# A change to a kernel

A Trainium2 kernel in Tile for eight cores. Each change is traced through the code before it is run; then its result is given, and at the end why.

## The inputs

From the reference program:

~~~python
kernel_name = 'mk_decoder_postln_d1_seqx_r4_2f5ab5'
~~~

The reference program's inputs, by name, type and shape, before any split over the cores:

~~~text
x: bfloat16 [8, 256, 256]
ctx_1024: bfloat16 [8, 256, 256]
L0_attn_Wq: bfloat16 [256, 256]
L0_attn_Wk: bfloat16 [256, 256]
L0_attn_Wv: bfloat16 [256, 256]
L0_attn_Wf: bfloat16 [256, 256]
L0_attn_g_norm_w: bfloat16 [64]
L0_attn_Wo: bfloat16 [256, 256]
L0_xattn_W_Q: bfloat16 [16, 256, 16]
L0_xattn_W_K: bfloat16 [16, 256, 16]
L0_xattn_W_V: bfloat16 [16, 256, 16]
L0_xattn_g_w: bfloat16 [256, 256]
L0_xattn_g_b: bfloat16 [256]
L0_xattn_out_w: bfloat16 [256, 256]
L0_xattn_out_b: bfloat16 [256]
L0_ffn_w1: bfloat16 [256, 1024]
L0_ffn_b1: bfloat16 [1024]
L0_ffn_w2: bfloat16 [1024, 256]
L0_ffn_b2: bfloat16 [256]
~~~

## The kernel

This version passes the check below.

~~~python
import numpy as np
import ml_dtypes
from concourse.libnrt import PhysicalAddress, logical_to_physical_core_id
from concourse.replica_groups import get_dma_mask_from_physical
from concourse import mybir
BF = mybir.dt.bfloat16
F32 = mybir.dt.float32
AF = mybir.ActivationFunctionType
OP = mybir.AluOpType
AX = mybir.AxisListType
ID, DM, TRI = 0, 128, 512
NA = 640
CCAT, M64, BO64, BO16, BDM, ONE, EK = 0, 384, 448, 576, 704, 832, 960
NB = 1472
def input_shard_spec():
    b = (("core_a", "core_b", "hbm"), None, None)
    return {"x": b, "ctx_1024": b}
def _consts():
    a = np.zeros((128, NA), np.float32)
    c = np.zeros((128, NB), np.float32)
    i = np.arange(128)
    eye = np.eye(128, dtype=np.float32)
    ci, co = eye - 1.0 / 256, np.full((128, 128), -1.0 / 256, np.float32)
    a[:, ID:ID + 128] = eye
    le = (i[:, None] <= i[None, :]).astype(np.float32)
    half = (i[:, None] <= 63).astype(np.float32)
    d = [half - le, 1.0 - le, np.broadcast_to(half, (128, 128))]
    a[:, DM:DM + 384] = np.concatenate(d, 1) / 8.0
    a[:, TRI:TRI + 128] = le
    c[:, CCAT:CCAT + 384] = np.concatenate([ci, co, ci], 1)
    c[:, M64:M64 + 64] = ((i[:, None] % 64) <= np.arange(64)[None, :])
    c[:, BO64:BO64 + 128] = (i[:, None] // 64 == i[None, :] // 64) / 64.0
    c[:, BO16:BO16 + 128] = (i[:, None] // 16 == i[None, :] // 16) / 16.0
    c[:, BDM:BDM + 128] = (i[:, None] // 16 == i[None, :] // 16)
    c[:, ONE:ONE + 128] = 1.0 / 256
    dd = np.arange(256)
    c[:, EK:EK + 256] = (dd[None, :] == 2 * i[:, None])
    c[:, EK + 256:EK + 512] = (dd[None, :] == 2 * i[:, None] + 1)
    return a.astype(ml_dtypes.bfloat16), c.astype(ml_dtypes.bfloat16)
def _rope():
    p = np.arange(128)
    t = np.arange(256, dtype=np.float64)
    gam = 1.0 - np.exp(np.linspace(np.log(1.0 / 32.0), np.log(1.0 / 512.0), 16))
    base = (np.arange(0, 16, 2) + 0.4 * 16) / (1.4 * 16)
    inv = 1.0 / 10000.0 ** (np.arange(8) / 8.0)
    out = np.zeros((128, 4, 2, 256))
    for g in range(2):
        h = g * 8 + p // 16
        e = p % 16
        f = e // 2
        sgn = np.where(e % 2 == 0, -1.0, 1.0)
        ang = t[None, :] * inv[f][:, None]
        sc = base[f][:, None] ** ((t[None, :] - 128) / 512.0)
        dec = gam[h][:, None] ** (t[None, :] - 128)
        out[:, 0, g] = np.cos(ang) * sc * dec
        out[:, 1, g] = np.sin(ang) * sc * dec * sgn[:, None]
        out[:, 2, g] = np.cos(ang) / sc / dec
        out[:, 3, g] = np.sin(ang) / sc / dec * sgn[:, None]
    return out.reshape(128, 2048).astype(np.float32).astype(ml_dtypes.bfloat16)
def kernel(tc, ins, outs):
    nc = tc.nc
    out = outs[0]
    V, S, P, T = nc.vector, nc.scalar, nc.gpsimd, nc.tensor
    ca, cb = _consts()
    adram = nc.inline_tensor(ca, name="kconsta")
    bdram = nc.inline_tensor(cb, name="kconstb")
    rdram = nc.inline_tensor(_rope(), name="krope")
    with tc.sbuf_pool(name="sb", bufs=1) as sb, tc.psum_pool(name="ps", bufs=1) as ps:
        def tl(shape, dt, name):
            return sb.tile(shape, dt, name=name, tag=name)
        tags = {0: ("A", 3), 1: ("B", 3), 2: ("C", 2)}
        def pt(q, shape, dt=F32):
            tag, n = tags[q]
            return ps.tile(shape, dt, name="bk" + tag, tag=tag, bufs=n)
        def mm(o, l, r, st=True, sp=True, **kw):
            return T.matmul(o, l, r, start=st, stop=sp, **kw)
        def act(o, i, f, **kw):
            return S.activation(o, i, f, **kw)
        def tt(o, a, b, op, e=None):
            return (e or V).tensor_tensor(o, a, b, op)
        def after(late, *early):
            for e in early:
                tc.add_manual_dep(
                    late.ins, e.ins.name,
                    mybir.DependencyInfo(mybir.DependencyClass.NoSync, mybir.DependencyReason.DATA),
                    reason="activation table order")
        l_silu = S.preload_act_table(AF.Silu)
        def wload(eng, key, name, n=256):
            w = tl([128, 2, n], BF, name)
            eng.dma_start(out=w[:], in_=ins[key].rearrange("(p k) n -> p k n", k=2))
            return w
        Y = nc.sync
        wz = tl([128, 512], BF, "wz")
        V.memset(wz[:], 0.0)
        every = [tl([128, 7, 256], BF, f"every{c}") for c in range(2)]
        for e in every:
            V.memset(e[:], 0.0)
        x_sb = tl([128, 2, 256], BF, "x_sb")
        Y.dma_start(out=x_sb[:], in_=ins["x"].rearrange("o (a p) d -> p (o a) d", p=128))
        cA = tl([128, NA], BF, "cA")
        S.dma_start(out=cA[:], in_=adram[:, :])
        Wq = wload(Y, "L0_attn_Wq", "Wq")
        Wk = wload(S, "L0_attn_Wk", "Wk")
        Wf = wload(Y, "L0_attn_Wf", "Wf")
        ctx_sb = tl([128, 2, 256], BF, "ctx_sb")
        S.dma_start(out=ctx_sb[:], in_=ins["ctx_1024"].rearrange("o (a p) d -> p (o a) d", p=128))
        def hload(eng, key, name):
            w = tl([128, 16, 2, 16], BF, name)
            eng.dma_start(out=w[:].rearrange("p h k e -> p h (k e)"), in_=ins[key].rearrange("h (p k) e -> p h (k e)", k=2))
            return w
        Xk0 = hload(Y, "L0_xattn_W_K", "Xk0")
        rope = tl([128, 4, 2, 256], BF, "rope")
        rview = rdram.rearrange("p (a g t) -> p a g t", a=4, g=2)
        Y.dma_start(out=rope[:, 2:4], in_=rview[:, 2:4])
        Xv = hload(Y, "L0_xattn_W_V", "Xv")
        Wv = wload(Y, "L0_attn_Wv", "Wv")
        cB = tl([128, NB], BF, "cB")
        Y.dma_start(out=cB[:], in_=bdram[:, :])
        Wo = tl([128, 2, 256], BF, "Wo")
        Y.dma_start(out=Wo[:], in_=ins["L0_attn_Wo"].rearrange("(a p) n -> p a n", p=128))
        Xq0 = hload(Y, "L0_xattn_W_Q", "Xq0")
        Y.dma_start(out=rope[:, 0:2], in_=rview[:, 0:2])
        gw = tl([128, 2, 256], BF, "gw")
        Y.dma_start(out=gw[:], in_=ins["L0_xattn_g_w"].rearrange("(a p) n -> p a n", p=128))
        ow = wload(Y, "L0_xattn_out_w", "ow")
        w1 = wload(Y, "L0_ffn_w1", "w1", 1024)
        w2 = tl([128, 8, 256], BF, "w2")
        Y.dma_start(out=w2[:], in_=ins["L0_ffn_w2"].rearrange("(a p) n -> p a n", p=128))
        ones = tl([128, 128], BF, "ones")
        P.memset(ones[:], 1.0)
        ident = cA[:, ID:ID + 128]
        tri = cA[:, TRI:TRI + 128]
        m64 = cB[:, M64:M64 + 64]
        bo64 = cB[:, BO64:BO64 + 128]
        bo16 = cB[:, BO16:BO16 + 128]
        bdm = cB[:, BDM:BDM + 128]
        one = cB[:, ONE:ONE + 128]
        def cmat(k, k2):
            return cB[:, CCAT:CCAT + 128] if k == k2 else cB[:, CCAT + 128:CCAT + 256]
        def transposed(src, o, s, q, eng=None):
            p = pt(q, [128, 2, 128], BF)
            for k in range(2):
                T.transpose(p[:, k], src[:, s, k::2], ident)
            return V.tensor_copy(o[:, :, s * 128:(s + 1) * 128], p[:])
        C = range(2)
        TS = [slice(c * 128, (c + 1) * 128) for c in C]
        eng = mybir.EngineType
        def ordered(w, name):
            r = tl([128, 2, 16, 16], BF, name)
            P.tensor_copy(r[:], w[:].rearrange("p h k e -> p k h e"))
            return r
        def swapped(w, name):
            r = tl([128, 2, 16, 16], BF, name)
            a = w[:].rearrange("p h k (i two) -> p k h i two", two=2)
            b = r[:].rearrange("p k h (i two) -> p k h i two", two=2)
            for k in range(2):
                P.tensor_copy(b[:, k, :, :, 0], a[:, k, :, :, 1])
                P.tensor_copy(b[:, k, :, :, 1], a[:, k, :, :, 0])
            return r
        G = {}
        xT = tl([128, 2, 256], BF, "xT")
        cT = tl([128, 2, 256], BF, "cT")
        rows = tl([128, 1792], BF, "rows")
        gn = tl([128, 1], BF, "gn")
        obc = tl([128, 2], BF, "obc")
        vps = [tl([128, 2, 8, 2, 16], BF, f"vp{s}") for s in C]
        gnf = tl([128, 1], F32, "gnf")
        wm = tl([128, 2, 128], F32, "wm")
        Xvc = tl([128, 2, 16, 16], BF, "Xvc")
        kh = tl([128, 2, 256], BF, "kh")
        kht = tl([128, 2, 256], BF, "kht")
        def prep_dma():
            for q in range(2):
                P.dma_start(out=gn[q * 64:(q + 1) * 64, :], in_=ins["L0_attn_g_norm_w"].rearrange("(p o) -> p o", o=1))
            P.memset(rows[:], 0.0)
            for key, lo, hi in (("L0_xattn_g_b", 0, 256), ("L0_ffn_b2", 512, 768), ("L0_ffn_b1", 768, 1792)):
                P.dma_start(out=rows[0:1, lo:hi], in_=ins[key].rearrange("(o n) -> o n", o=1))
            P.dma_start(out=obc[:], in_=ins["L0_xattn_out_b"].rearrange("(p k) -> p k", k=2))
        def prep_k():
            G["Xk"] = ordered(Xk0, "Xk")
            G["Xks"] = swapped(Xk0, "Xks")
        def prep_v():
            xvt = tl([128, 16, 2, 8], F32, "xvt")
            tt(xvt[:], Xv[:, :, :, 0:8], Xv[:, :, :, 8:16], OP.add, P)
            for n in (4, 2, 1):
                tt(xvt[:, :, :, 0:n], xvt[:, :, :, 0:n], xvt[:, :, :, n:2 * n], OP.add, P)
            P.tensor_scalar(xvt[:, :, :, 0:1], xvt[:, :, :, 0:1], 1.0 / 16, None, OP.mult)
            for k in range(2):
                tt(Xvc[:, k], Xv[:, :, k], xvt[:, :, k, 0:1].broadcast_to([128, 16, 16]), OP.subtract, P)
            for s in C:
                P.memset(vps[s][:], 0.0)
        def prep_o():
            P.tensor_copy(gnf[:], gn[:])
            tt(wm[:], Wo[:, :, 0:128], Wo[:, :, 128:256], OP.add, P)
            h = 64
            while h:
                tt(wm[..., 0:h], wm[..., 0:h], wm[..., h:2 * h], OP.add, P)
                h //= 2
            P.tensor_scalar(wm[..., 0:1], wm[..., 0:1], 1.0 / 256, None, OP.mult)
        def prep_q():
            G["Xq"] = ordered(Xq0, "Xq")
            G["Xqs"] = swapped(Xq0, "Xqs")
        def transposed(src, o, s, q):
            p = pt(q, [128, 2, 128], BF)
            for k in range(2):
                T.transpose(p[:, k], src[:, s, k::2], ident)
            V.tensor_copy(o[:, :, s * 128:(s + 1) * 128], p[:])
        def side_k(j):
            p = pt(2, [128, 2, 256])
            wv = G["Xk" if j == 0 else "Xks"][:].rearrange("p k h e -> p k (h e)")
            for g in range(2):
                for k in range(2):
                    mm(p[:, g], wv[:, k, g * 128:(g + 1) * 128], cT[:, k], k == 0, k == 1)
            tt((kh if j == 0 else kht)[:], p[:], rope[:, 2 + j], OP.mult)
        def side_kadd():
            tt(kh[:], kh[:], kht[:], OP.add)
        kpar = [tl([128, 2, 256], BF, f"kp{j}") for j in range(2)]
        def side_kp():
            par = tl([128, 2], F32, "par")
            V.tensor_reduce(
                par[:], cB[:, BDM:BDM + 128].rearrange("p (r two e) -> p two r e", two=2, e=16)[:, :, :, 0], AX.X, OP.add)
            for j in range(2):
                V.tensor_scalar(kpar[j][:], kh[:], par[:, j:j + 1], None, OP.mult)
        vv = [tl([128, 256], BF, f"xv{s}") for s in C]
        kN = tl([128, 2, 256], BF, "kN")
        def side_v(s):
            p = pt(2, [128, 256])
            for k in range(2):
                mm(p[:], cT[:, k, TS[s]], Xvc[:, k].rearrange("p h e -> p (h e)"), k == 0, k == 1)
            act(vv[s][:], p[:], AF.Copy)
            pr = vv[s][:].rearrange("p (r two e) -> p r two e", two=2, e=16)
            for j in range(2):
                P.tensor_copy(vps[s][:, j, :, j], pr[:, :, j])
        def side_kn(s):
            pk = pt(2, [128, 2, 128], BF)
            for g in range(2):
                T.transpose(pk[:, g], kh[:, g, TS[s]], ident)
            act(kN[:, s], pk[:].rearrange("p g e -> p (g e)"), AF.Copy)
        stt = [None] * 4
        def side_state(c):
            p = pt(2, [128, 2, 128])
            for g in range(2):
                gs = slice(g * 128, (g + 1) * 128)
                n = (c + 1) // 2
                for s in range(n):
                    r = slice(0, 64) if (s + 1) * 2 > c else slice(0, 128)
                    mm(p[:, g], kN[r, s, gs], vv[s][r, gs], s == 0, s == n - 1)
            st = stt[c] = tl([128, 2, 128], BF, f"st{c}")
            tt(st[:], p[:], bdm.unsqueeze(1).broadcast_to([128, 2, 128]), OP.mult)
        Woc = tl([128, 2, 256], BF, "Woc")
        def side_wo():
            for hp in range(2):
                V.tensor_scalar(Woc[:, hp], Wo[:, hp], wm[:, hp, 0:1], gnf[:], OP.subtract, OP.mult)
        gwT = tl([128, 2, 256], BF, "gwT")
        owT = tl([128, 2, 256], BF, "owT")
        def side_gw():
            p = pt(2, [128, 2, 2, 128], BF)
            for k in range(2):
                for g in range(2):
                    T.transpose(p[:, k, g], gw[:, g, k::2], ident)
            act(gwT[:], p[:].rearrange("p k g d -> p k (g d)"), AF.Copy)
        def side_ow():
            p = pt(2, [128, 2, 256])
            for g in range(2):
                for k in range(2):
                    mm(p[:, g], ow[:, k, g * 128:(g + 1) * 128], cB[:, CCAT + 128 * k:CCAT + 128 * k + 256], k == 0, k == 1)
            act(owT[:], p[:], AF.Copy)
        def side_ob():
            p = pt(2, [128, 256])
            for k in range(2):
                mm(p[0:1], obc[:, k:k + 1], cB[:, CCAT + 128 * k:CCAT + 128 * k + 256], k == 0, k == 1)
            act(rows[0:1, 256:512], p[0:1], AF.Copy)
        qk, v_, f8, s_, aa, zf = ([None] * 2 for _ in range(6))
        A_, X_, E_, St, StT, sc, U_, L_, Z_, Pp, PT, s2 = ([None] * 2 for _ in range(12))
        o_, sq_, ss_, r_, on_, y_, x1, x2 = ([None] * 2 for _ in range(8))
        qh, qt, gate, zc, pg, sims, rt, rb, rg, hT, mv_, rs_, pr_ = ([None] * 2 for _ in range(13))
        zq_ = [None] * 2
        def m_qk(c):
            zq = zq_[c]
            for j, W in enumerate((Wq, Wk)):
                for hp in range(2):
                    for k in range(2):
                        mm(zq[:, 2 * j + hp], W[:, k, hp * 128:(hp + 1) * 128], xT[:, k, TS[c]], k == 0, k == 1)
            qk[c] = tl([128, 4, 128], BF, f"qk{c}")
            act(qk[c][:].rearrange("p a t -> p (a t)"), zq[:].rearrange("p a t -> p (a t)"), AF.Silu)
        def m_z(c):
            z = zf[c] = pt(c, [128, 256])
            for k in range(2):
                mm(z[:], xT[:, k, TS[c]], Wf[:, k, :], k == 0, k == 1)
            aa[c] = tl([128, 256], F32, f"fa{c}")
            act(aa[c][:], z[:], AF.Abs)
        def m_f1(c):
            act(aa[c][:], aa[c][:], AF.Exp, scale=-1.0)
        def m_f2(c):
            act(aa[c][:], aa[c][:], AF.Ln, bias=1.0)
            f8[c] = tl([128, 256], BF, f"f8{c}")
            V.scalar_tensor_tensor(f8[c][:], zf[c][:], 0.0, aa[c][:], OP.min, OP.subtract)
        def m_ge(c):
            ge = tl([128, 256], F32, f"ge{c}")
            act(ge[:], f8[c][:], AF.Exp, scale=0.125)
            s_[c] = tl([128, 256], F32, f"s{c}")
            V.tensor_scalar(s_[c][:], ge[:], -1.0, 1.0, OP.mult, OP.add)
        def dmat(i):
            return cA[:, DM + 128 * i:DM + 128 * (i + 1)]
        def m_A(c):
            A = A_[c] = pt(c, [128, c + 1, 256])
            if c == 0:
                mm(A[:, 0], dmat(0), f8[0][:])
            else:
                mm(A[:, 1], dmat(0), f8[1][:])
                mm(A[:, 0], dmat(1), f8[0][:], True, False)
                mm(A[:, 0], dmat(2), f8[1][:], False, True)
        def m_X(c):
            X = X_[c] = tl([128, c + 1, 256], F32, f"X{c}")
            act(X[:], A_[c][:], AF.Exp)
        def m_E(c):
            E = E_[c] = tl([128, 256], F32, f"E{c}")
            act(E[:], A_[c][:, c], AF.Exp, scale=-1.0)
        def m_St(c):
            W = St[c] = tl([128, c + 1, 256], BF, f"St{c}")
            for j in range(c + 1):
                tt(W[:, j], X_[c][:, j], s_[j][:], OP.mult)
        def m_v(c):
            pv = pt(c, [128, 256])
            for k in range(2):
                mm(pv[:], xT[:, k, TS[c]], Wv[:, k, :], k == 0, k == 1)
            v_[c] = tl([128, 256], BF, f"v{c}")
            act(v_[c][:], pv[:], AF.Copy)
        def m_StT(c):
            p = pt(c, [128, 2 * (c + 1), 128], BF)
            for j in range(c + 1):
                for hp in range(2):
                    T.transpose(p[:, 2 * j + hp], St[c][:, j, hp * 128:(hp + 1) * 128], ident)
            WT = StT[c] = tl([128, 2 * (c + 1), 128], BF, f"StT{c}")
            act(WT[:], p[:], AF.Copy)
        def scores_mm(c, par, lhs, rhs):
            pr = slice(par * 64, par * 64 + 64)
            p = pt(c, [128, 2, c + 1, 128])
            for hp in range(2):
                for j in range(c + 1):
                    mm(p[:, hp, j], lhs(j, hp)[pr], rhs(hp)[pr])
            return p
        def scores_out(c, par, p, scale, name):
            r = [tl([128, 2, 128], BF, f"{name}{c}{par}{j}") for j in range(c + 1)]
            if c == 1:
                act(r[0][:], p[:, :, 0], AF.Copy, scale=scale)
            V.scalar_tensor_tensor(
                r[c][:], p[:, :, c], scale, tri.unsqueeze(1).broadcast_to([128, 2, 128]), OP.mult, OP.mult)
            return r
        def m_sc(c):
            ps_ = [scores_mm(c, par, lambda j, hp: qk[j][:, 2 + hp], lambda hp: qk[c][:, hp]) for par in range(2)]
            sc[c] = [scores_out(c, par, ps_[par], 0.125, "sc") for par in range(2)]
        def m_U(c):
            U = U_[c] = pt(c, [128, 256])
            for h in range(4):
                hp, par = h // 2, h % 2
                for j in range(c + 1):
                    mm(U[:, h * 64:(h + 1) * 64], sc[c][par][j][:, hp], St[c][:, j, h * 64:(h + 1) * 64], j == 0, j == c)
        def m_L(c):
            L = L_[c] = tl([128, 256], F32, f"L{c}")
            tt(L[:], U_[c][:], E_[c][:], OP.mult)
        def m_max(c):
            Z_[c] = tl([128, 4], F32, f"mx{c}")
            V.tensor_reduce(Z_[c][:], L_[c][:].rearrange("p (h m) -> p h m", h=4), AX.X, OP.max)
        def m_sub(c):
            L4 = L_[c][:].rearrange("p (h m) -> p h m", h=4)
            tt(L4, L4, Z_[c][:].unsqueeze(2).broadcast_to([128, 4, 64]), OP.subtract)
        def m_exp(c):
            act(L_[c][:], L_[c][:], AF.Exp)
        def m_P(c):
            Pp[c] = tl([128, 256], BF, f"Pt{c}")
            tt(Pp[c][:], L_[c][:], E_[c][:], OP.mult)
        def m_PT(c):
            p = pt(c, [128, 2, 128], BF)
            for hp in range(2):
                T.transpose(p[:, hp], Pp[c][:, hp * 128:(hp + 1) * 128], ident)
            PT[c] = tl([128, 2, 128], BF, f"PT{c}")
            act(PT[c][:], p[:], AF.Copy)
        def m_Z(c):
            Z = tl([128, 4], F32, f"Z{c}")
            V.tensor_reduce(Z[:], L_[c][:].rearrange("p (h m) -> p h m", h=4), AX.X, OP.add)
            V.scalar_tensor_tensor(Z[:], Z[:], 1e-5, Z[:], OP.mult, OP.mult)
            zhl = tl([128, 2, 4], BF, f"zhl{c}")
            P.tensor_copy(zhl[:, 0], Z[:])
            tt(zhl[:, 1], Z[:], zhl[:, 0], OP.subtract, P)
            Z_[c] = tl([128, 2, 4, 64], BF, f"Z2{c}")
            P.tensor_copy(Z_[c][:], zhl[:].unsqueeze(3).broadcast_to([128, 2, 4, 64]))
        def m_s2mm(c):
            s2[c] = [scores_mm(c, par, lambda j, hp: StT[c][:, 2 * j + hp], lambda hp: PT[c][:, hp]) for par in range(2)]
        def m_s2(c):
            s2[c] = [scores_out(c, par, s2[c][par], 1.0, "s2") for par in range(2)]
        def m_o(c):
            o = o_[c] = pt(c, [128, 2, 128])
            for par in range(2):
                for hp in range(2):
                    h = 2 * hp + par
                    for j in range(c + 1):
                        mm(o[par * 64:par * 64 + 64, hp], v_[j][:, h * 64:(h + 1) * 64], s2[c][par][j][:, hp], j == 0, j == c)
            sq_[c] = tl([128, 256], BF, f"osq{c}")
            act(sq_[c][:], o[:].rearrange("p a t -> p (a t)"), AF.Square)
        def m_Zmm(c):
            ss_[c] = pt(c, [128, 256])
            for hp in range(2):
                hs = slice(hp * 128, hp * 128 + 128)
                for n in range(2):
                    mm(ss_[c][:, hs], Z_[c][:, n, 2 * hp:2 * hp + 2].rearrange("p a v -> p (a v)"), ident, hp == 0 and n == 0, False)
        def m_ss(c):
            for hp in range(2):
                hs = slice(hp * 128, hp * 128 + 128)
                mm(ss_[c][:, hs], bo64, sq_[c][:, hs], False, hp == 1)
            r_[c] = tl([128, 256], F32, f"or{c}")
            act(r_[c][:], ss_[c][:], AF.Ln)
        def m_rexp(c):
            act(r_[c][:], r_[c][:], AF.Exp, scale=-0.5)
            on_[c] = tl([128, 2, 128], BF, f"on{c}")
            tt(on_[c][:].rearrange("p a t -> p (a t)"), o_[c][:].rearrange("p a t -> p (a t)"), r_[c][:], OP.mult)
        def m_yx(c):
            y = y_[c] = pt(c, [128, 2, 128])
            for k in range(2):
                for k2 in range(2):
                    mm(y[:, k], cmat(k, k2), xT[:, k2, TS[c]], k == 0 and k2 == 0, False)
        def m_y1(c):
            for k in range(2):
                for hp in range(2):
                    mm(y_[c][:, k], Woc[:, hp, k::2], on_[c][:, hp], False, k == 1 and hp == 1)
        def n_sq(c, name):
            sq_[c] = tl([128, 2, 128], BF, f"{name}sq{c}")
            act(sq_[c][:], y_[c][:], AF.Square)
        def n_var(c, name):
            var = pt(c, [128, 128])
            for k in range(2):
                mm(var[:], one, sq_[c][:, k], k == 0, k == 1)
            r_[c] = tl([128, 128], F32, f"{name}r{c}")
            act(r_[c][:], var[:], AF.Ln, bias=1e-5)
        def n_out(c, name):
            act(r_[c][:], r_[c][:], AF.Exp, scale=-0.5)
            o = tl([128, 2, 128], BF, f"{name}o{c}")
            tt(o[:], y_[c][:], r_[c][:].unsqueeze(1).broadcast_to([128, 2, 128]), OP.mult)
            return o
        def m_q(c):
            qh[c] = tl([128, 2, 128], BF, f"qh{c}")
            qt[c] = tl([128, 2, 128], BF, f"qt{c}")
            for j, ww in enumerate((G["Xq"], G["Xqs"])):
                p = pt(c, [128, 2, 128])
                wv = ww[:].rearrange("p k h e -> p k (h e)")
                for g in range(2):
                    for k in range(2):
                        mm(p[:, g], wv[:, k, g * 128:(g + 1) * 128], x1[c][:, k], k == 0, k == 1)
                tt((qh if j == 0 else qt)[c][:], p[:], rope[:, j, :, TS[c]], OP.mult)
        def m_gmm(c):
            p = pg[c] = pt(c, [128, 2, 128])
            for g in range(2):
                mm(p[:, g], rows[:, g * 128:(g + 1) * 128], ones[:], True, False)
                for k in range(2):
                    mm(p[:, g], gwT[:, k, g * 128:(g + 1) * 128], x1[c][:, k], False, k == 1)
            zc[c] = tl([128, 256], F32, f"xg{c}")
            act(zc[c][:], p[:].rearrange("p g t -> p (g t)"), AF.Relu, bias=40.0)
        def m_g1(c):
            act(zc[c][:], zc[c][:], AF.Exp, scale=-1.0, bias=40.0)
        def m_g2(c):
            act(zc[c][:], zc[c][:], AF.Ln, bias=1.0)
        def m_g3(c):
            act(zc[c][:], zc[c][:], AF.Exp, scale=-1.0)
        def m_gate(c):
            gate[c] = tl([128, 2, 128], BF, f"gate{c}")
            tt(gate[c][:].rearrange("p g t -> p (g t)"), pg[c][:].rearrange("p g t -> p (g t)"), zc[c][:], OP.mult)
        def m_qadd(c):
            tt(qh[c][:], qh[c][:], qt[c][:], OP.add)
            sims[c] = [None] * 4
        def m_sim(c, r):
            rs = slice(32 * r, 32 * r + 32)
            p = pt(c, [128, 4, 64])
            for g in range(2):
                for j in range(2):
                    for ch in range(2):
                        cs = slice(c * 128 + ch * 64, c * 128 + ch * 64 + 64)
                        mm(p[ch * 64:ch * 64 + 64, 2 * g + j], kpar[j][rs, g, cs],
                           qh[c][rs, g, ch * 64:ch * 64 + 64], tile_position=(32 * r, 64 * ch))
            sims[c][r] = p
        def m_simout(c, r):
            m = tl([128, 4, 64], BF, f"sim{c}{r}")
            tt(m[:], sims[c][r][:], m64.unsqueeze(1).broadcast_to([128, 4, 64]), OP.mult)
            sims[c][r] = m
        def m_pv(c):
            rt[c] = tl([128, 2, 128], BF, f"rt{c}")
            sq_[c] = tl([128, 2, 128], BF, f"rsq{c}")
            pp = [pt(c, [128, 2, 64]) for ch in range(2)]
            for ch in range(2):
                n = 2 * c + ch
                hs = slice(ch * 64, ch * 64 + 64)
                for g in range(2):
                    if n > 0:
                        mm(pp[ch][:, g], stt[n][:, g], qh[c][:, g, hs], g == 0, False)
            for ch in range(2):
                n = 2 * c + ch
                hs = slice(ch * 64, ch * 64 + 64)
                for g in range(2):
                    for r in range(4):
                        for j in range(2):
                            mm(pp[ch][32 * r:32 * r + 32, g],
                               vps[c][hs, j, 4 * g + r].rearrange("p a e -> p (a e)"),
                               sims[c][r][hs, 2 * g + j],
                               n == 0 and g == 0 and j == 0, g == 1 and j == 1, tile_position=(64 * ch, 32 * r))
            pr_[c] = pp
            for ch in range(2):
                act(sq_[c][:, :, ch * 64:ch * 64 + 64], pp[ch][:], AF.Square)
        def m_rt(c):
            for ch in range(2):
                hs = slice(ch * 64, ch * 64 + 64)
                tt(rt[c][:, :, hs], pr_[c][ch][:], gate[c][:, :, hs], OP.mult)
        def m_gn(c):
            ss = pt(c, [128, 256])
            mm(ss[:], bo16, sq_[c][:].rearrange("p g t -> p (g t)"))
            r_[c] = tl([128, 256], F32, f"rrl{c}")
            act(r_[c][:], ss[:], AF.Ln, bias=1e-5)
        def m_rg(c):
            rb[c] = tl([128, 256], BF, f"rr{c}")
            act(rb[c][:], r_[c][:], AF.Exp, scale=-0.5)
            rg[c] = tl([128, 2, 128], BF, f"rg{c}")
            tt(rg[c][:].rearrange("p g t -> p (g t)"), rt[c][:].rearrange("p g t -> p (g t)"), rb[c][:], OP.mult)
        def m_y2x(c):
            y = y_[c] = pt(c, [128, 2, 128])
            for k in range(2):
                mm(y[:, k], rows[:, 256 + 128 * k:384 + 128 * k], ones[:], k == 0, False)
                for k2 in range(2):
                    mm(y[:, k], cmat(k, k2), x1[c][:, k2], False, False)
        def m_y2(c):
            for k in range(2):
                for g in range(2):
                    mm(y_[c][:, k], owT[:, g, k * 128:(k + 1) * 128], rg[c][:, g], False, k == 1 and g == 1)
        def m_hb(c):
            hT[c] = tl([128, 8, 128], BF, f"hT{c}")
            pr_[c] = [pt(c, [128, 4, 128]) for _ in range(2)]
            for ff in range(8):
                mm(pr_[c][ff // 4][:, ff % 4], rows[:, 768 + ff * 128:768 + (ff + 1) * 128], ones[:], ff % 4 == 0, False)
        def m_h(c, half):
            for f in range(4):
                ff = half * 4 + f
                for k in range(2):
                    mm(pr_[c][half][:, f], w1[:, k, ff * 128:(ff + 1) * 128], x2[c][:, k], False, f == 3 and k == 1)
        def m_gelu(c, half):
            act(hT[c][:, half * 4:half * 4 + 4], pr_[c][half][:], AF.Gelu)
        def m_yf0(c):
            y = y_[c] = pt(c, [128, 256])
            mm(y[:], ones[:], rows[:, 512:768], True, False)
            for k in range(2):
                mm(y[:], x2[c][:, k], cB[:, EK + 256 * k:EK + 256 * k + 256], False, False)
        def m_yf(c, half):
            for f in range(4 * half, 4 * half + 4):
                mm(y_[c][:], hT[c][:, f], w2[:, f], False, f == 7)
        def m_bn(c):
            bs = tl([128, 6], F32, f"bs{c}")
            V.bn_stats(bs[:], y_[c][:])
            mv_[c] = tl([128, 2], F32, f"mv{c}")
            V.bn_aggr(mv_[c][:], bs[:])
        def m_l3(c):
            rs_[c] = tl([128, 1], F32, f"rs{c}")
            act(rs_[c][:], mv_[c][:, 1:2], AF.Ln, bias=1e-5)
            act(rs_[c][:], rs_[c][:], AF.Exp, scale=-0.5)
        mine = [tl([128, 256], BF, f"mine{c}") for c in C]
        def m_fin(c):
            V.tensor_scalar(mine[c][:], y_[c][:], mv_[c][:, 0:1], rs_[c][:], OP.subtract, OP.mult)
        def both(f, *a):
            f(1, *a)
            f(0, *a)
        with tc.manual_schedule(engines={eng.PE, eng.Activation, eng.DVE, eng.Pool}):
            prep_dma()
            prep_k()
            prep_v()
            for c in (1, 0):
                zq_[c] = pt(c, [128, 4, 128])
            for n in range(6):
                mm(zq_[1][:].rearrange("p a t -> p (a t)"), wz[:, 0:128], wz[:])
            transposed(x_sb, xT, 1, 1)
            transposed(x_sb, xT, 0, 0)
            both(m_qk)
            S.preload_act_table_set("natural_log_exp_and_others")
            both(m_z)
            transposed(ctx_sb, cT, 0, 2)
            transposed(ctx_sb, cT, 1, 2)
            side_k(0)
            both(m_f1)
            both(m_f2)
            side_k(1)
            prep_o()
            prep_q()
            both(m_ge)
            both(m_A)
            m_X(1)
            m_X(0)
            both(m_E)
            m_St(1)
            both(m_sc)
            m_St(0)
            both(m_U)
            m_StT(1)
            m_L(1)
            m_v(1)
            m_StT(0)
            m_L(0)
            both(m_max)
            m_v(0)
            both(m_sub)
            side_kadd()
            side_gw()
            both(m_exp)
            both(m_P)
            both(m_PT)
            side_ow()
            side_ob()
            both(m_Z)
            both(m_s2mm)
            both(m_s2)
            side_v(0)
            side_kp()
            side_v(1)
            both(m_o)
            side_kn(0)
            both(m_Zmm)
            side_kn(1)
            side_wo()
            both(m_ss)
            side_state(1)
            side_state(2)
            both(m_rexp)
            side_state(3)
            both(m_yx)
            both(m_y1)
            for c in (1, 0):
                n_sq(c, "n1")
            for c in (1, 0):
                n_var(c, "n1")
            for c in (1, 0):
                x1[c] = n_out(c, "n1")
            both(m_q)
            both(m_gmm)
            both(m_qadd)
            both(m_g1)
            for r in range(2):
                m_sim(1, r)
            for r in range(2):
                m_simout(1, r)
            for r in range(2, 4):
                m_sim(1, r)
            both(m_g2)
            for r in range(2, 4):
                m_simout(1, r)
            for r in range(2):
                m_sim(0, r)
            both(m_g3)
            m_gate(1)
            for r in range(2):
                m_simout(0, r)
            for r in range(2, 4):
                m_sim(0, r)
            m_pv(1)
            for r in range(2, 4):
                m_simout(0, r)
            m_gate(0)
            m_rt(1)
            m_pv(0)
            m_gn(1)
            m_rt(0)
            m_y2x(1)
            m_rg(1)
            m_gn(0)
            m_y2x(0)
            m_rg(0)
            m_y2(1)
            m_y2(0)
            for c in (1, 0):
                n_sq(c, "n2")
            for c in (1, 0):
                n_var(c, "n2")
            for c in (1, 0):
                x2[c] = n_out(c, "n2")
            S.preload_act_table(AF.Gelu)
            both(m_hb)
            for c in (1, 0):
                m_h(c, 0)
                m_h(c, 1)
                m_gelu(c, 0)
                m_gelu(c, 1)
            both(m_yf0)
            for c in (1, 0):
                m_yf(c, 0)
                m_yf(c, 1)
            S.preload_act_table_set("natural_log_exp_and_others")
            both(m_bn)
            both(m_l3)
            both(m_fin)
        def route(arm):
            rank = arm.logical % 8
            dst = logical_to_physical_core_id(arm.logical - rank, arm.node_id_4)
            return rank, PhysicalAddress.from_phys(dst, node_id=arm.node_id_4), get_dma_mask_from_physical(arm.pa.phys, dst)
        def engines(arm):
            n = 0
            for rank in range(1, 8):
                src = logical_to_physical_core_id(arm.logical + rank, arm.node_id_4)
                n += get_dma_mask_from_physical(src, arm.pa.phys).bit_count()
            return n
        with tc.collective(replica_groups=[list(range(8))], shared_outs=[e[:] for e in every], sems=2) as cc:
            for arm in tc.SwitchCoreId([eng.Pool], n=128):
                rank, to, mask = route(arm)
                if rank == 0:
                    cc.wait_entry_barrier(synchronizes=[e[:] for e in every])
                for c in (1, 0):
                    if rank:
                        cc.remote_dma(
                            every[c][:, rank - 1], mine[c][:], remote_sem=cc.sems[c],
                            pid=to.pnc, routing_id=to.rid, dma_engine_mask=mask)
                    else:
                        cc.wait_inc(cc.sems[c], engines(arm), acquire=[every[c][:]])
        for c in (1, 0):
            S.dma_start(out=out[0, c * 128:(c + 1) * 128], in_=mine[c][:])
            nc.sync.dma_start(
                out=out[1:8, c * 128:(c + 1) * 128].rearrange("r p d -> p r d"), in_=every[c][:])
~~~

## The check

Each version is built for the chip and then run in the instruction-level simulator with its race detector on. The run must end, and the outputs must be finite and agree with the reference within bounds. A version can fail by a data race, a semaphore race, a deadlock, NaN or inf, wrong values, a read of memory that it has not written, or a refusal by the build. The simulator fills memory that was never written with NaN and refuses most reads of bytes that still belong to an earlier tile. Tile gives a tile its slot at its first write; tiles of one tag take their slots in the order in which the code first writes them, while other ready work may be reordered; a deadlock over slots is found when the kernel is built.

## Change 1, to the kernel above

~~~diff
--- before.py
+++ after.py
@@ -84,7 +84,7 @@
                     late.ins, e.ins.name,
                     mybir.DependencyInfo(mybir.DependencyClass.NoSync, mybir.DependencyReason.DATA),
                     reason="activation table order")
-        l_silu = S.preload_act_table(AF.Silu)
+        S.preload_act_table_set("natural_log_exp_and_others")
         def wload(eng, key, name, n=256):
             w = tl([128, 2, n], BF, name)
             eng.dma_start(out=w[:], in_=ins[key].rearrange("(p k) n -> p k n", k=2))
@@ -99,9 +99,9 @@
         Y.dma_start(out=x_sb[:], in_=ins["x"].rearrange("o (a p) d -> p (o a) d", p=128))
         cA = tl([128, NA], BF, "cA")
         S.dma_start(out=cA[:], in_=adram[:, :])
-        Wq = wload(Y, "L0_attn_Wq", "Wq")
-        Wk = wload(S, "L0_attn_Wk", "Wk")
         Wf = wload(Y, "L0_attn_Wf", "Wf")
+        Wq = wload(S, "L0_attn_Wq", "Wq")
+        Wk = wload(Y, "L0_attn_Wk", "Wk")
         ctx_sb = tl([128, 2, 256], BF, "ctx_sb")
         S.dma_start(out=ctx_sb[:], in_=ins["ctx_1024"].rearrange("o (a p) d -> p (o a) d", p=128))
         def hload(eng, key, name):
@@ -205,13 +205,16 @@
             for k in range(2):
                 T.transpose(p[:, k], src[:, s, k::2], ident)
             V.tensor_copy(o[:, :, s * 128:(s + 1) * 128], p[:])
+        kp_ = [None] * 2
         def side_k(j):
             p = pt(2, [128, 2, 256])
             wv = G["Xk" if j == 0 else "Xks"][:].rearrange("p k h e -> p k (h e)")
             for g in range(2):
                 for k in range(2):
                     mm(p[:, g], wv[:, k, g * 128:(g + 1) * 128], cT[:, k], k == 0, k == 1)
-            tt((kh if j == 0 else kht)[:], p[:], rope[:, 2 + j], OP.mult)
+            kp_[j] = p
+        def side_kr(j):
+            tt((kh if j == 0 else kht)[:], kp_[j][:], rope[:, 2 + j], OP.mult)
         def side_kadd():
             tt(kh[:], kh[:], kht[:], OP.add)
         kpar = [tl([128, 2, 256], BF, f"kp{j}") for j in range(2)]
@@ -273,14 +276,18 @@
         qk, v_, f8, s_, aa, zf = ([None] * 2 for _ in range(6))
         A_, X_, E_, St, StT, sc, U_, L_, Z_, Pp, PT, s2 = ([None] * 2 for _ in range(12))
         o_, sq_, ss_, r_, on_, y_, x1, x2 = ([None] * 2 for _ in range(8))
-        qh, qt, gate, zc, pg, sims, rt, rb, rg, hT, mv_, rs_, pr_ = ([None] * 2 for _ in range(13))
+        qh, qt, gate, zc, pg, rt, rb, rg, hT, mv_, rs_, pr_ = ([None] * 2 for _ in range(12))
         zq_ = [None] * 2
+        ff_ = [None] * 2
+        sims = [[None] * 4 for _ in C]
         def m_qk(c):
             zq = zq_[c]
             for j, W in enumerate((Wq, Wk)):
                 for hp in range(2):
                     for k in range(2):
                         mm(zq[:, 2 * j + hp], W[:, k, hp * 128:(hp + 1) * 128], xT[:, k, TS[c]], k == 0, k == 1)
+        def m_silu(c):
+            zq = zq_[c]
             qk[c] = tl([128, 4, 128], BF, f"qk{c}")
             act(qk[c][:].rearrange("p a t -> p (a t)"), zq[:].rearrange("p a t -> p (a t)"), AF.Silu)
         def m_z(c):
@@ -298,6 +305,9 @@
         def m_ge(c):
             ge = tl([128, 256], F32, f"ge{c}")
             act(ge[:], f8[c][:], AF.Exp, scale=0.125)
+            s_[c] = ge
+        def m_s(c):
+            ge = s_[c]
             s_[c] = tl([128, 256], F32, f"s{c}")
             V.tensor_scalar(s_[c][:], ge[:], -1.0, 1.0, OP.mult, OP.add)
         def dmat(i):
@@ -332,7 +342,7 @@
                 for hp in range(2):
                     T.transpose(p[:, 2 * j + hp], St[c][:, j, hp * 128:(hp + 1) * 128], ident)
             WT = StT[c] = tl([128, 2 * (c + 1), 128], BF, f"StT{c}")
-            act(WT[:], p[:], AF.Copy)
+            V.tensor_copy(WT[:], p[:])
         def scores_mm(c, par, lhs, rhs):
             pr = slice(par * 64, par * 64 + 64)
             p = pt(c, [128, 2, c + 1, 128])
@@ -348,7 +358,9 @@
                 r[c][:], p[:, :, c], scale, tri.unsqueeze(1).broadcast_to([128, 2, 128]), OP.mult, OP.mult)
             return r
         def m_sc(c):
-            ps_ = [scores_mm(c, par, lambda j, hp: qk[j][:, 2 + hp], lambda hp: qk[c][:, hp]) for par in range(2)]
+            sc[c] = [scores_mm(c, par, lambda j, hp: qk[j][:, 2 + hp], lambda hp: qk[c][:, hp]) for par in range(2)]
+        def m_scout(c):
+            ps_ = sc[c]
             sc[c] = [scores_out(c, par, ps_[par], 0.125, "sc") for par in range(2)]
         def m_U(c):
             U = U_[c] = pt(c, [128, 256])
@@ -464,18 +476,16 @@
         def m_gate(c):
             gate[c] = tl([128, 2, 128], BF, f"gate{c}")
             tt(gate[c][:].rearrange("p g t -> p (g t)"), pg[c][:].rearrange("p g t -> p (g t)"), zc[c][:], OP.mult)
-        def m_qadd(c):
-            tt(qh[c][:], qh[c][:], qt[c][:], OP.add)
-            sims[c] = [None] * 4
         def m_sim(c, r):
             rs = slice(32 * r, 32 * r + 32)
             p = pt(c, [128, 4, 64])
             for g in range(2):
                 for j in range(2):
-                    for ch in range(2):
-                        cs = slice(c * 128 + ch * 64, c * 128 + ch * 64 + 64)
-                        mm(p[ch * 64:ch * 64 + 64, 2 * g + j], kpar[j][rs, g, cs],
-                           qh[c][rs, g, ch * 64:ch * 64 + 64], tile_position=(32 * r, 64 * ch))
+                    for i, q in enumerate((qh[c], qt[c])):
+                        for ch in range(2):
+                            cs = slice(c * 128 + ch * 64, c * 128 + ch * 64 + 64)
+                            mm(p[ch * 64:ch * 64 + 64, 2 * g + j], kpar[j][rs, g, cs],
+                               q[rs, g, ch * 64:ch * 64 + 64], i == 0, i == 1, tile_position=(32 * r, 64 * ch))
             sims[c][r] = p
         def m_simout(c, r):
             m = tl([128, 4, 64], BF, f"sim{c}{r}")
@@ -484,30 +494,28 @@
         def m_pv(c):
             rt[c] = tl([128, 2, 128], BF, f"rt{c}")
             sq_[c] = tl([128, 2, 128], BF, f"rsq{c}")
-            pp = [pt(c, [128, 2, 64]) for ch in range(2)]
-            for ch in range(2):
+            pp = pr_[c] = pt(c, [128, 2, 128])
+            first = True
+            for ch in (1, 0):
                 n = 2 * c + ch
                 hs = slice(ch * 64, ch * 64 + 64)
                 for g in range(2):
-                    if n > 0:
-                        mm(pp[ch][:, g], stt[n][:, g], qh[c][:, g, hs], g == 0, False)
+                    for q in (qh[c], qt[c]):
+                        if n > 0:
+                            mm(pp[:, g, hs], stt[n][:, g], q[:, g, hs], first, False)
+                            first = False
             for ch in range(2):
-                n = 2 * c + ch
                 hs = slice(ch * 64, ch * 64 + 64)
                 for g in range(2):
                     for r in range(4):
                         for j in range(2):
-                            mm(pp[ch][32 * r:32 * r + 32, g],
+                            mm(pp[32 * r:32 * r + 32, g, hs],
                                vps[c][hs, j, 4 * g + r].rearrange("p a e -> p (a e)"),
                                sims[c][r][hs, 2 * g + j],
-                               n == 0 and g == 0 and j == 0, g == 1 and j == 1, tile_position=(64 * ch, 32 * r))
-            pr_[c] = pp
-            for ch in range(2):
-                act(sq_[c][:, :, ch * 64:ch * 64 + 64], pp[ch][:], AF.Square)
+                               False, ch == 1 and g == 1 and j == 1, tile_position=(64 * ch, 32 * r))
+            act(sq_[c][:], pp[:], AF.Square)
         def m_rt(c):
-            for ch in range(2):
-                hs = slice(ch * 64, ch * 64 + 64)
-                tt(rt[c][:, :, hs], pr_[c][ch][:], gate[c][:, :, hs], OP.mult)
+            tt(rt[c][:], pr_[c][:], gate[c][:], OP.mult)
         def m_gn(c):
             ss = pt(c, [128, 256])
             mm(ss[:], bo16, sq_[c][:].rearrange("p g t -> p (g t)"))
@@ -540,9 +548,11 @@
                     mm(pr_[c][half][:, f], w1[:, k, ff * 128:(ff + 1) * 128], x2[c][:, k], False, f == 3 and k == 1)
         def m_gelu(c, half):
             act(hT[c][:, half * 4:half * 4 + 4], pr_[c][half][:], AF.Gelu)
+        def m_yfb(c):
+            y = ff_[c] = pt(2, [128, 256])
+            mm(y[:], ones[:], rows[:, 512:768], True, False)
         def m_yf0(c):
-            y = y_[c] = pt(c, [128, 256])
-            mm(y[:], ones[:], rows[:, 512:768], True, False)
+            y = y_[c] = ff_[c]
             for k in range(2):
                 mm(y[:], x2[c][:, k], cB[:, EK + 256 * k:EK + 256 * k + 256], False, False)
         def m_yf(c, half):
@@ -561,134 +571,147 @@
         def m_fin(c):
             V.tensor_scalar(mine[c][:], y_[c][:], mv_[c][:, 0:1], rs_[c][:], OP.subtract, OP.mult)
         def both(f, *a):
+            f(0, *a)
             f(1, *a)
-            f(0, *a)
         with tc.manual_schedule(engines={eng.PE, eng.Activation, eng.DVE, eng.Pool}):
             prep_dma()
             prep_k()
             prep_v()
-            for c in (1, 0):
+            for c in C:
                 zq_[c] = pt(c, [128, 4, 128])
             for n in range(6):
                 mm(zq_[1][:].rearrange("p a t -> p (a t)"), wz[:, 0:128], wz[:])
+            transposed(x_sb, xT, 0, 0)
             transposed(x_sb, xT, 1, 1)
-            transposed(x_sb, xT, 0, 0)
+            both(m_z)
             both(m_qk)
-            S.preload_act_table_set("natural_log_exp_and_others")
-            both(m_z)
+            both(m_f1)
+            both(m_f2)
+            both(m_ge)
+            both(m_A)
             transposed(ctx_sb, cT, 0, 2)
             transposed(ctx_sb, cT, 1, 2)
+            both(m_s)
+            both(m_X)
+            both(m_E)
+            both(m_St)
             side_k(0)
-            both(m_f1)
-            both(m_f2)
             side_k(1)
+            S.preload_act_table(AF.Silu)
+            both(m_silu)
+            side_kr(0)
+            m_StT(1)
+            m_StT(0)
             prep_o()
             prep_q()
-            both(m_ge)
-            both(m_A)
-            m_X(1)
-            m_X(0)
-            both(m_E)
-            m_St(1)
             both(m_sc)
-            m_St(0)
+            both(m_scout)
+            S.preload_act_table_set("natural_log_exp_and_others")
             both(m_U)
-            m_StT(1)
+            m_L(0)
+            m_max(0)
             m_L(1)
+            m_sub(0)
+            m_max(1)
+            m_sub(1)
+            m_v(0)
             m_v(1)
-            m_StT(0)
-            m_L(0)
-            both(m_max)
-            m_v(0)
-            both(m_sub)
-            side_kadd()
-            side_gw()
             both(m_exp)
             both(m_P)
             both(m_PT)
+            side_v(0)
+            m_Z(0)
+            side_kr(1)
+            both(m_s2mm)
+            both(m_s2)
+            side_v(1)
+            m_Z(1)
+            side_kadd()
+            both(m_o)
+            side_kn(0)
+            side_kn(1)
+            both(m_Zmm)
+            both(m_ss)
+            side_kp()
+            side_wo()
+            both(m_rexp)
+            both(m_yx)
+            side_gw()
+            both(m_y1)
+            side_state(1)
+            side_state(2)
+            side_state(3)
+            for c in C:
+                n_sq(c, "n1")
+            for c in C:
+                n_var(c, "n1")
+            for c in C:
+                x1[c] = n_out(c, "n1")
             side_ow()
             side_ob()
-            both(m_Z)
-            both(m_s2mm)
-            both(m_s2)
-            side_v(0)
-            side_kp()
-            side_v(1)
-            both(m_o)
-            side_kn(0)
-            both(m_Zmm)
-            side_kn(1)
-            side_wo()
-            both(m_ss)
-            side_state(1)
-            side_state(2)
-            both(m_rexp)
-            side_state(3)
-            both(m_yx)
-            both(m_y1)
-            for c in (1, 0):
-                n_sq(c, "n1")
-            for c in (1, 0):
-                n_var(c, "n1")
-            for c in (1, 0):
-                x1[c] = n_out(c, "n1")
             both(m_q)
             both(m_gmm)
-            both(m_qadd)
             both(m_g1)
-            for r in range(2):
-                m_sim(1, r)
-            for r in range(2):
-                m_simout(1, r)
-            for r in range(2, 4):
-                m_sim(1, r)
+            m_sim(0, 0)
+            m_sim(0, 1)
+            m_simout(0, 0)
+            m_simout(0, 1)
+            m_sim(0, 2)
+            m_sim(0, 3)
             both(m_g2)
-            for r in range(2, 4):
-                m_simout(1, r)
-            for r in range(2):
-                m_sim(0, r)
+            m_simout(0, 2)
+            m_simout(0, 3)
+            m_sim(1, 0)
+            m_sim(1, 1)
             both(m_g3)
+            m_gate(0)
+            m_simout(1, 0)
+            m_simout(1, 1)
+            m_pv(0)
+            m_sim(1, 2)
+            m_sim(1, 3)
+            m_rt(0)
+            m_simout(1, 2)
+            m_simout(1, 3)
+            m_gn(0)
             m_gate(1)
-            for r in range(2):
-                m_simout(0, r)
-            for r in range(2, 4):
-                m_sim(0, r)
             m_pv(1)
-            for r in range(2, 4):
-                m_simout(0, r)
-            m_gate(0)
-            m_rt(1)
-            m_pv(0)
-            m_gn(1)
-            m_rt(0)
-            m_y2x(1)
-            m_rg(1)
-            m_gn(0)
             m_y2x(0)
             m_rg(0)
+            m_rt(1)
+            m_gn(1)
+            m_y2x(1)
+            m_y2(0)
+            m_rg(1)
             m_y2(1)
-            m_y2(0)
-            for c in (1, 0):
+            for c in C:
                 n_sq(c, "n2")
-            for c in (1, 0):
+            for c in C:
                 n_var(c, "n2")
-            for c in (1, 0):
+            both(m_yfb)
+            both(m_hb)
+            for c in C:
                 x2[c] = n_out(c, "n2")
             S.preload_act_table(AF.Gelu)
-            both(m_hb)
-            for c in (1, 0):
-                m_h(c, 0)
-                m_h(c, 1)
-                m_gelu(c, 0)
-                m_gelu(c, 1)
-            both(m_yf0)
-            for c in (1, 0):
-                m_yf(c, 0)
-                m_yf(c, 1)
+            m_h(0, 0)
+            m_h(0, 1)
+            m_gelu(0, 0)
+            m_gelu(0, 1)
+            m_yf0(0)
+            m_h(1, 0)
+            m_h(1, 1)
+            m_gelu(1, 0)
+            m_gelu(1, 1)
             S.preload_act_table_set("natural_log_exp_and_others")
-            both(m_bn)
-            both(m_l3)
-            both(m_fin)
+            m_yf(0, 0)
+            m_yf(0, 1)
+            m_yf0(1)
+            m_yf(1, 0)
+            m_yf(1, 1)
+            for c in C:
+                m_bn(c)
+                m_l3(c)
+                m_fin(c)
         def route(arm):
             rank = arm.logical % 8
             dst = logical_to_physical_core_id(arm.logical - rank, arm.node_id_4)
@@ -704,14 +727,16 @@
                 rank, to, mask = route(arm)
                 if rank == 0:
                     cc.wait_entry_barrier(synchronizes=[e[:] for e in every])
-                for c in (1, 0):
+                for c in C:
                     if rank:
                         cc.remote_dma(
                             every[c][:, rank - 1], mine[c][:], remote_sem=cc.sems[c],
                             pid=to.pnc, routing_id=to.rid, dma_engine_mask=mask)
                     else:
                         cc.wait_inc(cc.sems[c], engines(arm), acquire=[every[c][:]])
-        for c in (1, 0):
-            S.dma_start(out=out[0, c * 128:(c + 1) * 128], in_=mine[c][:])
-            nc.sync.dma_start(
-                out=out[1:8, c * 128:(c + 1) * 128].rearrange("r p d -> p r d"), in_=every[c][:])
+        def gathered(c):
+            Y.dma_start(out=out[1:8, c * 128:(c + 1) * 128].rearrange("r p d -> p r d"), in_=every[c][:])
+        gathered(0)
+        for c in C:
+            Y.dma_start(out=out[0, c * 128:(c + 1) * 128], in_=mine[c][:])
+        gathered(1)
~~~

### Trace

1. Hunks in diff order.
 - The first table preload becomes the natural-log/exp set. The weight loads `Wf`, `Wq`, `Wk` change order, and `Wq` and `Wk` change queue.
 - `side_k` is split from `side_kr`, so tag C tiles live on in `kp_`.
 - `sims` is built up front. `ff_` is added.
 - `m_qk` loses its Silu to `m_silu`. `m_ge` loses its affine step to `m_s`.
 - `m_StT` copies with VectorE. `m_sc` is split from `m_scout`.
 - `m_qadd` is removed. `m_sim` accumulates over `qh` and `qt`.
 - `m_pv` uses one PSUM tile `[128, 2, 128]` instead of one per `ch`. `m_rt` and Square act on the whole tile.
 - `m_yfb` puts the ffn bias into tag C.
 - `both` runs 0 then 1, and the schedule is rearranged.
 - The gather runs c=0 first, and the output DMAs all go on `Y`.

2. Do the new preloads leave each activation with its table? Abs, Exp and Ln of `m_z`, `m_f1`, `m_f2`, `m_ge`, `m_X`, `m_E` follow the natural-log set. Silu is preloaded just before `both(m_silu)`, and the only activation after it under that table is Copy in `scores_out`. The natural-log set returns before `m_exp`. Gelu is loaded after both `n_out` calls, and the set returns after `m_gelu(1, 1)`, before `m_l3`. Every function meets its set.

3. Are the renamed values written before they are read? `s_[c] = ge` is replaced in `both(m_s)`, which precedes `both(m_St)`; St(1) needs `s_[0]` and `s_[1]`, and both exist. `sc[c]` holds PSUM tiles until `both(m_scout)`, before `both(m_U)`. `kp_[j]` is set by `side_k(j)` before `side_kr(j)`. `kh` is complete at `side_kadd()`, ahead of `side_kn` and `side_kp`. `stt[1..3]` are written before `m_pv`. `ff_` is set in `both(m_yfb)` before `m_yf0`. `kpar` precedes `m_sim`. No name is read early.

4. Tag A, three slots. The first writes are the x transpose, z0 and zq0. `A_[0]` takes the slot of the copied transpose. StT(0) takes z0's, released after `m_f2(0)`. The two score tiles come after `m_silu(0)` and `m_E(0)` have released zq0 and `A_[0]`. U then has the slot StT gave back. Tag B is alike, with zq1 first because of the warm-up matmuls; StT(1) needs z1, which is released by `m_f2(1)`. Neither waits on later work of its own queue.

5. Later in tag A: pg0, sim(0,0) and sim(0,1) fill three slots. `m_simout(0, 0)` and `m_simout(0, 1)` release two before sim(0,2) and sim(0,3). `m_gate(0)` and the four simouts precede `m_pv(0)`, which now needs one slot rather than two. At `m_hb(0)`, y0 is live until `n_out`, and two bias tiles fill the other slots once Ln has read var. Tag B: pg1 with sims 0 and 1, then simouts, then sims 2 and 3, the same count. No cycle.

6. Tag C, two slots. The ctx transposes release theirs through VectorE. kp0 and kp1 hold both until `side_kr(0)` and `side_kr(1)`. `side_v(0)` takes kp0's slot. `side_kr(1)` waits only on earlier VectorE work and on `rope`; `side_v(1)` comes after it. `m_yfb` takes both slots after `side_ob`, and no later C tile asks for one. Deadlock is closed here too.

7. `m_sim` accumulation: does a start wipe a live partial sum? For column 0 the order is i=0 ch=0 (quadrants 0-1, start), i=0 ch=1 (quadrants 2-3, start), i=1 ch=0, i=1 ch=1. The two starts clear different quadrants. Column 1 starts once column 0 is finished, and the bits cleared then are no longer needed. The sum is kpar·qh + kpar·qt, which equals the removed add. Each `r` keeps its own tile, so one tile sees one row tile.

8. `m_pv` written-bits. For c=0, ch=1 gives n=1: `mm(pp[:, 0, 64:128], stt[1][:, 0], ...)` carries start and covers all four quadrants of the bank. g=1 finds clear bits and overwrites. ch=0 has n=0 and no state matmul, so its columns stay clear: j=0 overwrites and j=1 adds. For c=1 the first matmul is n=3, and n=2 follows without start. The numbers come out right in issue order.

9. `m_pv` banks. Which array rows write this one tile? The second loop uses `tile_position=(64 * ch, 32 * r)` with operands on `hs`. ch=0 is on rows 0-63 and ch=1 on rows 64-127. Both write `pp[32 * r:32 * r + 32, g, hs]`, and `pp` is 1 KiB per partition, so one bank. Before, `pp[ch]` gave each row tile its own bank.

10. Trace of that loop. ch=0 issues 16 matmuls, ending with g=1: r=0, 1, 2, 3 with j=0, 1. ch=1 then begins at g=0, r=0 on quadrant 0, with r=3 of ch=0 just issued on quadrant 3. Each streams 64 columns. No line places another engine's work or a semaphore between them, and both are on TensorE. The Trainium skill's TensorE page says matmuls on different row groups run concurrently, starting about 4 ns apart. So ch=1's r=0 can start while ch=0's late matmuls are still streaming, and r=1, r=2, r=3 of ch=1 follow into quadrants ch=0 has just been writing.

11. Does queue order protect this? The Trainium skill's PSUM page says different row tiles cannot access the same bank at the same time, that software must synchronise them, and that two such writes into one bank × quadrant raise the collision error. Tile gives two TensorE writes queue order only. Disjoint columns do not help, as the conflict is by bank. The state matmuls use all 128 rows, so they share rows with either tile; the unordered pair is ch=0 against ch=1. This suspicion stays open, in `m_pv(0)` and in `m_pv(1)`.

12. Remaining places. `m_StT` reads bf16 PSUM with VectorE, which is legal. `m_rt` and Square both read the tile on two engines, and the bank tracking orders them. `remote_dma` and `wait_inc` both go c=0 then c=1, each with its own `cc.sems[c]`. `gathered(c)` reads `every[c]` after its acquire, and `mine[c]` is written by `m_fin`. These close.

13. Weighing: deadlock, values and unwritten reads were followed and closed. The one fault left is two row tiles writing one PSUM bank with nothing but queue order, met first in `m_pv(0)`. Whether the detector counts neighbouring quadrants or only the same one leaves some doubt. The forecast is a PSUM bank conflict.

Verdict before the run: it fails with a data race (chance of passing: 35 in 100).

### Result

The version failed with a data race.

~~~text
concourse.bass_interp.WorkerRaceCondition: Worker process crashed during simulation: 1 (exit code 1), 2 (exit code 1), 3 (exit code 1), 4 (exit code 1), 5 (exit code 1), 6 (exit code 1), 7 (exit code 1), 8 (exit code 1)
Worker 1 raised bass_rust.PsumBankConflict: PSUM bank conflict (core 0): PE WRITE(bkA_756) and the earlier PE WRITE(bkA_756) both use PSUM bank 1, partitions 0-31, and nothing orders them: the earlier instruction is PE instruction #608 and engine PE is only synchronized with PE instructions through #516. PSUM collision: two Tensor Engine matmuls from different row tiles (stationary operands at SBUF partitions 0 and 64, tiling mode 64x32) write the same PSUM bank quadrant (partitions 0-31 and 0-31) without ordering. The PE array runs different row tiles of one tiling mode concurrently; on trn2  [cut]
Prior Instruction I-770 :  PE Matmult out=[dt.float32@bkA_756_set+128:[[256, 32], [1, 64]]] in=[dt.bfloat16@sim00_668_set+192:[[256, 64], [1, 64]], dt.bfloat16@vp0_149_set+384:[[512, 64], [1, 32]]] start_tensor_calc=False stop_tensor_calc=False tile_size=(64, 32) tile_position=(0, 0) ldweights=False  layer=timed_kernel
Current Instruction I-777 :  PE Matmult out=[dt.float32@bkA_756_set+64:[[256, 32], [1, 64]]] in=[dt.bfloat16@sim00_668_set+16384:[[256, 64], [1, 64]], dt.bfloat16@vp0_149_set+32768:[[512, 64], [1, 32]]] start_tensor_calc=False stop_tensor_calc=False tile_size=(64, 32) tile_position=(64, 0) ldweights=False  layer=timed_kernel
Prior Instruction Traceback:
File "kernel.py", line 670, in kernel
m_pv(0)
File "kernel.py", line 512, in m_pv
mm(pp[32 * r:32 * r + 32, g, hs],
File "kernel.py", line 76, in mm
return T.matmul(o, l, r, start=st, stop=sp, **kw)
~~~

## Trying a fix

Steps 9 to 11 found this fault. In m_pv(0), I-770 (ch=0, row tile 0) and I-777 (ch=1, row tile 64) both write bkA_756, bank 1, partitions 0-31. Each ch needs its own bank; m_pv(1) has the same slip and shares the repair.

~~~diff
--- before.py
+++ after.py
@@ -495,14 +495,12 @@
             rt[c] = tl([128, 2, 128], BF, f"rt{c}")
             sq_[c] = tl([128, 2, 128], BF, f"rsq{c}")
-            pp = pr_[c] = pt(c, [128, 2, 128])
-            first = True
+            pp = pr_[c] = [pt(c, [128, 2, 64]) for _ in range(2)]
             for ch in (1, 0):
                 n = 2 * c + ch
                 hs = slice(ch * 64, ch * 64 + 64)
                 for g in range(2):
-                    for q in (qh[c], qt[c]):
+                    for i, q in enumerate((qh[c], qt[c])):
                         if n > 0:
-                            mm(pp[:, g, hs], stt[n][:, g], q[:, g, hs], first, False)
-                            first = False
+                            mm(pp[ch][:, g], stt[n][:, g], q[:, g, hs], g == 0 and i == 0, False)
             for ch in range(2):
                 hs = slice(ch * 64, ch * 64 + 64)
@@ -510,11 +508,14 @@
                     for r in range(4):
                         for j in range(2):
-                            mm(pp[32 * r:32 * r + 32, g, hs],
+                            mm(pp[ch][32 * r:32 * r + 32, g],
                                vps[c][hs, j, 4 * g + r].rearrange("p a e -> p (a e)"),
                                sims[c][r][hs, 2 * g + j],
-                               False, ch == 1 and g == 1 and j == 1, tile_position=(64 * ch, 32 * r))
-            act(sq_[c][:], pp[:], AF.Square)
+                               c == 0 and ch == 0 and g == 0 and j == 0, g == 1 and j == 1, tile_position=(64 * ch, 32 * r))
+            for ch in range(2):
+                act(sq_[c][:, :, ch * 64:ch * 64 + 64], pp[ch][:], AF.Square)
         def m_rt(c):
-            tt(rt[c][:], pr_[c][:], gate[c][:], OP.mult)
+            for ch in range(2):
+                hs = slice(ch * 64, ch * 64 + 64)
+                tt(rt[c][:, :, hs], pr_[c][ch][:], gate[c][:, :, hs], OP.mult)
         def m_gn(c):
             ss = pt(c, [128, 256])
~~~

Rows 0-63 and 64-127 now write different banks. Each bank gets one start per quadrant, including the c=0, ch=0 case without a state matmul. m_pv takes two of three slots, all free after the gate and simouts; m_gn takes the third, and m_y2x waits for m_rt, issued earlier. No slot cycle appears. The main remaining risk is a later fault in the rearranged feed-forward or gather that this one hid. Chance of passing: 87 in 100.

The patched version passed the check.

The patched version passes, so the reported conflict is gone and none followed; it was not run on a chip. It cures the fault: each `ch` again has its own tile, hence its own bank, in both `m_pv(0)` and `m_pv(1)`. It gives up the single tile with its whole-tile Square and `m_rt`, and keeps the accumulation over `qh` and `qt`. The pass does not prove any one hunk alone.

## Why change 1 failed

The deciding rule is that different row tiles of one tiling mode run concurrently and may not write one bank quadrant unordered; the message and the Trainium skill's PSUM page agree. Before the change, `[pt(c, [128, 2, 64]) for ch in range(2)]` kept them apart. A chip is at risk: that page measured the collision error at four or more fp32 columns per matmul, and these write 64. This kernel on a chip: not run.

The trace in hindsight. Steps 9 to 11 decided it, and they hold. Step 6 slips where it says that `side_kr(1)` waits only on earlier VectorE work and on `rope`: it also reads `kp_[1]`, which the TensorE matmuls of `side_k(1)` write. Those matmuls come earlier in the code, so its conclusion of no deadlock holds. The reported pair lies in one quadrant, so the doubt in step 13 about neighbouring quadrants did not matter; whether the detector objects to those stays untested. The patched version passes with the slot, table and `m_sim` changes of steps 2 to 7 in place. Its `m_pv` needs two slots again where step 5 counted one, and the build found no deadlock. No run showed a second fault.

To carry over. When several PSUM tiles are merged into one, check whether matmuls from different row tiles of one tiling mode (here 64-row stationary operands that start at partitions 0 and 64) now write the same bank quadrant with nothing but TensorE queue order between them; disjoint columns do not separate them.
